# A change to a kernel

A Trainium2 kernel in raw Bass. Each change is traced through the code before it is run; then its result is given, and at the end why.

## The inputs

From the reference program:

~~~python
kernel_name = 'mk_recurrent_d1_jaxref_r8_0c49fc'
~~~

The reference program's inputs, by name, type and shape:

~~~text
L0_attn_x: float32 [2, 512, 512]
L0_attn_wq_a: float32 [192, 512]
L0_attn_q_norm_w: float32 [192]
L0_attn_wq_b: float32 [6144, 192]
L0_attn_wkv_a: float32 [128, 512]
L0_attn_kv_norm_w: float32 [64]
L0_attn_wkv_b: float32 [8192, 64]
L0_attn_wo: float32 [512, 4096]
L0_ffn_W_base: float32 [512, 512]
L0_ffn_b_base: float32 [512]
L0_ffn_W_router: float32 [8, 512]
L0_ffn_lora_A: float32 [8, 16, 512]
L0_ffn_lora_B: float32 [8, 512, 16]
~~~

## The kernel

This version passes the check below. Parts that the changes do not touch are left out, as marked.

~~~python
import concourse.bass as bass
from concourse import mybir
from contextlib import ExitStack
f32 = mybir.dt.float32
f32r = mybir.dt.float32r
f16 = mybir.dt.float16
bf16 = mybir.dt.bfloat16
u32 = mybir.dt.uint32
ALU = mybir.AluOpType
ACT = mybir.ActivationFunctionType
AX = mybir.AxisListType
P = 128
B, S, D = 2, 512, 512
NT = B * S // P
KD = D // P
NH, NOPE, ROPE, VD = 32, 128, 64, 128
QL, KL = 192, 64
NE, R = 8, 16
EPS_LN, EPS_RMS = 1e-5, 1e-6
LORA_SCALE = 32.0 / 16.0
NQ = S // P
GT = 2
HP = 2
NP = NH // HP
GP = 2
NI = NP // GP
UPI = GP * B * HP
NU = NI * UPI
SPI = UPI * NQ
NN = NU * NQ
OPI = GP * B
NO = NI * OPI
C1 = QL + KL + ROPE + NE * R + NE
cQ, cC, cK, cH, cL = 0, QL, QL + KL, QL + KL + ROPE, QL + KL + ROPE + NE * R
PS = 32768.0
MASKED = -1e37
GV = 2
LEAD = 3
PIECES = 4
NB = 4
CONSTS = 8
wQ = 0
wR = wQ + HP * 256
wK = wR + 2 * HP * ROPE
WAF = wK + HP * KL
wV = 0
wO = wV + HP * KL
WMF = wO + HP * D
def fillers(it, s):
    pair, qt = it * GP + s // 16, s % 4
    out = []
    if it == 0 and s == 0:
        out.append(("A", 1))
    if s % 16 == 12 and pair + 2 < NP:
        out.append(("A", pair + 2))
    if qt == 3 and UPI * it + s // 4 + AHEAD < NU:
        out.append(("q", UPI * it + s // 4 + AHEAD))
    if s in (4, 6) and it == 0:
        out.append(("HT", s // 2 - 2))
    if s in FFN_STEPS and it == 0:
        out.append(("ffn", FFN_STEPS.index(s)))
    if s in OUT_STEPS and (it or s >= SPI - 4):
        out.append(("out", NT * (it if s >= SPI - 4 else it - 1) + OUT_STEPS.index(s)))
    if s in M_STEPS:
        out.append(("M", GP * it + M_STEPS.index(s)))
    return out
AHEAD = 4
FFN_STEPS = [8, 9, 12, 13, 14, 16, 17, 20]
OUT_STEPS = [29, 30, 1, 5, 6, 9, 13, 14]
M_STEPS = [21, 22]
PV_STEP = 2
SWAP = [i ^ 1 for i in range(32)]
START = [("A", 0), ("q", 0), ("q", 1), ("q", 2), ("q", 3)]
DRAIN = [("out", NT * (NI - 1) + t) for t in range(2, NT)]
RING = {}
for _item in START + [i for it in range(NI) for s in range(SPI) for i in fillers(it, s)] + DRAIN:
    RING[_item] = len(RING)
ORDER = list(RING)
DR = {_item: _n + 1 for _n, _item in enumerate(i for i in ORDER if i[0] != "q")}
RPI = sum(len(fillers(1, s)) for s in range(SPI))
DPI = RPI - UPI
def first_block(n):
    return (n % NQ) * 2 if n % 2 else 0
BLOCKS = [2 * (1 + 2), 2 * (3 + 4)]
def W(it, value, rate):
    return value if isinstance(it, int) else it * rate + (value - rate)
def attention_kernel(nc, x, w1, wb, lbt, wp, qw, kvw, bb, cosq, sinq, cosk, sink, identd, maskd,
                     iotad, out):
    ctx = ExitStack()
    with ctx:
        def sb(name, shape, dt=f32):
            return ctx.enter_context(nc.sbuf_tensor(name, shape, dt))
        def sem(name):
            return ctx.enter_context(nc.semaphore(name))
        bank = [ctx.enter_context(nc.psum_tensor(f"bank{i}", [P, 512], f32)) for i in range(8)]
        sBank, tBank, oBank, scratch, rBank = bank[0:4], bank[2:4], bank[4], bank[5], bank[6:8]
        ident = sb("ident", [P, P])
        mask = sb("mask", [P, S], bf16)
        CQ = sb("CQ", [P, S])
        SQ = sb("SQ", [P, S])
        CK = sb("CK", [P, NQ, ROPE])
        SK = sb("SK", [P, NQ, ROPE])
        qwb = sb("qwb", [P, QL])
        kvwb = sb("kvwb", [P, KL])
        kvcol = sb("kvcol", [P, 1])
        kvs = sb("kvs", [P, 1])
        bbb = sb("bbb", [P, D])
        iota = sb("iota", [P, NE])
        lbT = sb("lbT", [P, D])
        kTh, kTl = sb("kTh", [P, B * S], f32r), sb("kTl", [P, B * S], f32r)
        ch, cl = sb("ch", [P, NT, KL], f16), sb("cl", [P, NT, KL], f16)
        R1, R2, R3 = (sb(f"R{i}", [P, B * S], f32r) for i in (1, 2, 3))
        gate = sb("gate", [P, NT, D])
        Wbuf = sb("Wbuf", [P, 2 * (WAF + WMF)])
        WA = [Wbuf[:, i * WAF:(i + 1) * WAF] for i in range(2)]
        WM = [Wbuf[:, 2 * WAF + i * WMF:2 * WAF + (i + 1) * WMF] for i in range(2)]
        with ExitStack() as early:
            wbh, wbl = (early.enter_context(nc.sbuf_tensor(n, [P, KD, D], f32r)) for n in ("wbh", "wbl"))
        acc = sb("acc", [P, NT, D])
        xTh, xTl = sb("xTh", [P, KD, B * S], f32r), sb("xTl", [P, KD, B * S], f32r)
        hwT = sb("hwT", [P, NT, P])
        w1raw = Wbuf[:, 0:KD * C1].rearrange("p (k c) -> p k c", k=KD)
        wbraw = Wbuf[:, KD * D:2 * KD * D].rearrange("p (k c) -> p k c", k=KD)
        QWh = [sb(f"QWh{i}", [P, 2, HP, P], f32r) for i in range(2)]
        QWl = [sb(f"QWl{i}", [P, 2, HP, P], f32r) for i in range(2)]
        q32 = [sb(f"q32_{i}", [P, S]) for i in range(2)]
        qs = [sb(f"qs{i}", [P, S]) for i in range(2)]
        PN = [sb(f"probsHL{i}", [P, BLOCKS[i % 2] * P], f16) for i in range(4)]
        PT = [[sb(f"probsT{i}_{j}", [P, BLOCKS[j], P], f16) for j in range(2)] for i in range(3)]
        nmax = sb("nmax", [P, 8])
        sums = sb("sums", [P, 8])
        rinv = sb("rinv", [P, 4, 2])
        s_x = [sem(f"x{t}") for t in range(NT)]
        s_const, s_kconst, s_wbd = sem("constants_loaded"), sem("latent_constants_loaded"), sem("wb_loaded")
        s_w1d = [sem(f"w1_half{i}_loaded") for i in range(2)]
        s_wa = [sem(f"query_weights{i}_loaded") for i in range(2)]
        s_wm = [sem(f"merge_weights{i}_loaded") for i in range(2)]
        s_w1h, s_w1l, s_wbh, s_wbl = sem("w1_high"), sem("w1_low"), sem("wb_high"), sem("wb_low")
        s_dv, s_sq = sem("vector_chain"), sem("sqrt_done")
        s_rms = sem("rms_done")
        s_varq, s_eps = sem("variance_ready"), sem("eps_set")
        s_xn, s_xt, s_xh, s_xl = sem("xn_ready"), sem("xT_psum"), sem("xT_high"), sem("xT_low")
        s_pr, s_prc = sem("proj_psum"), sem("proj_copied")
        s_id, s_cf, s_qn, s_qd, s_kc, s_ch = (sem("identity_loaded"), sem("latents_normed"), sem("qn_ready"),
                                              sem("qn_doubled"), sem("kc_ready"), sem("latents_high"))
        s_ms = sem("mean_squares_ready")
        s_qk, s_qkh, s_qkl = sem("kcqn_psum"), sem("kcqn_high"), sem("kcqn_low")
        s_pool = sem("gpsimd_chain")
        s_ed, s_ex = sem("router_gap_ready"), sem("router_exp")
        s_hw, s_wt = sem("lora_hidden_ready"), sem("expert_weights_ready")
        s_sig, s_g = sem("sigmoid_ready"), sem("gate_ready")
        s_full, s_drained = sem("filler_psum"), sem("filler_drained")
        s_hi = sem("filler_high")
        s_wrh, s_wr = sem("rope_weights_high"), sem("rope_weights_split")
        s_sw = [sem(f"q_swapped{i}") for i in range(AHEAD)]
        s_qc, s_qv, s_qa, s_qh, s_ql = sem("q_copied"), sem("q_sin"), sem("q_roped"), sem("q_high"), sem("q_low")
        s_S, s_max, s_exp = sem("scores"), sem("row_max"), sem("row_exp")
        s_ph, s_pl = sem("probs_high"), sem("probs_low")
        s_T = [sem(f"probs_transposed{i}") for i in range(4)]
        s_rc, s_ri = sem("row_sums_inverted"), sem("row_scales_ready")
        s_PV, s_oh, s_o = sem("latent_out"), sem("latent_out_high"), sem("latent_out_split")
        s_acc0 = sem("acc_zeroed")
        s_fin, s_fm, s_fx, s_xr, s_out = (sem("attn_out_final"), sem("gated"), sem("residual_added"),
                                          sem("x_reloaded"), sem("stored"))
        s_last = sem("last_tile_done")
        s_base, s_based = sem("base_psum"), sem("base_drained")
        def unit_of(n):
            return n // NQ
        def turned(ob, h):
            return PT[ob % 2 if h == 0 else 2]
        start_ctx = ExitStack()
        def st(name, shape, dt=f32):
            return start_ctx.enter_context(nc.sbuf_tensor(name, shape, dt))
        w1h, w1l = st("w1h", [P, KD, C1], f32r), st("w1l", [P, KD, C1], f32r)
        xin = [st(f"xin{i}", [P, D]) for i in range(4)]
        xn = [st(f"xn{i}", [P, D]) for i in range(2)]
        pr = st("pr", [P, NT, C1])
        qn = st("qn", [P, NT, 256])
        kc = st("kc", [P, NT, KL + ROPE])
        eps = st("eps", [P, 1])
        early_root = st("early_root", [P, 1])
        stats = st("stats", [P, NT, 6])
        mv = st("mv", [P, NT, 2])
        rstd = st("rstd", [P, NT])
        ms = st("ms", [P, NT, 2])
        cf = st("cf", [P, NT, KL])
        t2 = st("t2", [P, NT, ROPE])
        top = st("top", [P, NT, 8])
        topi = st("topi", [P, NT, 8], u32)
        idx = st("idx", [P, NT, 2])
        gap = st("gap", [P, NT])
        eg = st("eg", [P, NT])
        p12 = st("p12", [P, 2, NT])
        oh = st("oh", [P, 2, NT, NE])
        kvw_s = st("kvw_s", [P, KL])
        hw = st("hw", [P, NT, NE * R])
        start_ctx.close()
        q32 += [sb(f"q32_{i}", [P, S]) for i in range(2, AHEAD)]
        qs += [sb(f"qs{i}", [P, S]) for i in range(2, AHEAD)]
        qh = [sb(f"qh{i}", [P, S], f32r) for i in range(4)]
        ql = [sb(f"ql{i}", [P, S], f32r) for i in range(4)]
        OTh, OTl = sb("OTh", [P, GP, B * S], f32r), sb("OTl", [P, GP, B * S], f32r)
        Mh, Ml = sb("Mh", [P, GP, D], f32r), sb("Ml", [P, GP, D], f32r)
        sig = [t[:, :] for t in q32 + qs]
        block = ctx.enter_context(nc.Block())
        x_t = x.rearrange("b (q p) d -> p (b q) d", p=P)
        out_t = out.rearrange("b (q p) d -> p (b q) d", p=P)
        xres = [Wbuf[:, t * D:(t + 1) * D] for t in range(NT)]
        @block.sync
        def _(sp):
            def load_x(t):
                if t >= 4:
                    sp.wait_ge(s_xn, t - 3)
                sp.dma_start(xin[t % 4][:, :], x_t[:, t, :]).then_inc(s_x[t], 16)
            for t in range(4):
                load_x(t)
            sp.dma_start(CK[:, :, :], cosk).then_inc(s_kconst, 16)
            sp.dma_start(SK[:, :, :], sink).then_inc(s_kconst, 16)
            sp.dma_start(qwb[:, :], qw.partition_broadcast(P)).then_inc(s_kconst, 16)
            sp.dma_start(kvwb[:, :], kvw.partition_broadcast(P)).then_inc(s_kconst, 16)
            sp.dma_start(wbraw, wb).then_inc(s_wbd, 16)
            for t in range(4, NT):
                load_x(t)
            def load(p, which, j):
                if which == "A":
                    c, n = j * WAF // PIECES, WAF // PIECES
                    sp.dma_start(WA[p % 2][:, c:c + n], wp[p, :, c:c + n]).then_inc(s_wa[p % 2], 16)
                else:
                    c, n = j * WMF // PIECES, WMF // PIECES
                    sp.dma_start(WM[p % 2][:, c:c + n], wp[p, :, WAF + c:WAF + c + n]).then_inc(s_wm[p % 2], 16)
            def load_all(p, which):
                for j in range(PIECES):
                    load(p, which, j)
            sp.wait_ge(s_w1l, 2)
            load_all(0, "A")
            for dst, src in ((CQ, cosq), (SQ, sinq), (mask, maskd), (iota, iotad), (lbT, lbt)):
                sp.dma_start(dst[:], src).then_inc(s_const, 16)
            sp.dma_start(bbb[:, :], bb.partition_broadcast(P)).then_inc(s_const, 16)
            for h in range(HP):
                sp.dma_start(kvcol[h * KL:(h + 1) * KL, :], kvw.rearrange("(c a) -> c a", a=1)).then_inc(s_const, 16)
            load_all(1, "A")
            sp.wait_ge(s_wbl, KD)
            load_all(0, "M")
            load_all(1, "M")
            sp.wait_ge(s_drained, DR["A", 0])
            sp.wait_ge(s_wr, 1)
            load_all(2, "A")
            def swap(u):
                i = u % AHEAD
                sp.wait_ge(s_qc, u + 1)
                sp.dma_start(qs[i][KL:P:2, :], q32[i][KL + 1:P:2, :]).then_inc(s_sw[i], 16)
                sp.dma_start(qs[i][KL + 1:P:2, :], q32[i][KL:P:2, :]).then_inc(s_sw[i], 16)
            def transpose_probs(m):
                ob, h = m // 4, (m // 2) % 2
                free = ob - 1 if h == 0 else ob
                sp.wait_ge(s_pl, 2 * m + 2)
                if free >= 1:
                    sp.wait_ge(s_PV, free)
                sp.dma_start_transpose(turned(ob, h)[m % 2][:, :, :], PN[m % 4][:, :]).then_inc(s_T[m % 4], 16)
            for n in range(NN):
                if n % 2 == 0:
                    transpose_probs(n // 2)
                for kind, p in fillers(n // SPI, n % SPI):
                    if kind == "q":
                        swap(p)
                for j in range(PIECES):
                    g = n - 3 - j
                    for kind, p in fillers(g // SPI, g % SPI) if g >= 0 else ():
                        if kind in ("A", "M") and p + 2 < NP:
                            if j == 0:
                                sp.wait_ge(s_drained, DR[kind, p])
                                if kind == "A":
                                    sp.wait_ge(s_wr, p + 1)
                            load(p + 2, kind, j)
            sp.wait_ge(s_drained, DR["M", NP - 1])
            sp.dma_start(Wbuf[:, :].rearrange("p (t d) -> p t d", t=NT), x_t).then_inc(s_xr, 16)
            for t in range(NT):
                if t < NT - 1:
                    sp.wait_ge(s_fx, t + 1)
                else:
                    sp.wait_ge(s_last, 1)
                sp.dma_start(out_t[:, t, :], acc[:, t, :]).then_inc(s_out, 16)
            sp.wait_ge(s_out, 16 * NT)
        @block.tensor
        def _(pe):
            pe.wait_ge(s_id, 16)
            three = ((0, 0), (0, 1), (1, 0))
            def x_transposes(t):
                pe.wait_ge(s_xn, t + 1)
                if t >= 2:
                    pe.wait_ge(s_xl, t - 1)
                for k in range(KD):
                    mm = pe.transpose(bank[t % 2][:, k * P:(k + 1) * P], xn[t % 2][:, k * P:(k + 1) * P], ident[:, :])
                mm.then_inc(s_xt, 1)
            def project(t):
                pe.wait_ge(s_xl, t + 1)
                if t >= 2:
                    pe.wait_ge(s_prc, t - 1)
                n, tok = 0, slice(t * P, (t + 1) * P)
                for k in range(KD):
                    if t == 0 and k % 2 == 0:
                        pe.wait_ge(s_w1l, k // 2 + 1)
                    for a, b in three:
# ... lines 304 to 307 left out
            def key_query_transposes(t):
                if t % GT == 0:
                    g = t // GT
                    pe.wait_ge(s_kc, g + 1)
                    pe.wait_ge(s_qn, g + 1)
                    pe.wait_ge(s_qd, g + 1)
                if t >= 2:
                    pe.wait_ge(s_qkl, t - 1)
                for j, src in enumerate((kc[:, t, :], qn[:, t, 0:P], qn[:, t, P:2 * P])):
                    mm = pe.transpose(bank[4 + t % 2][:, j * P:(j + 1) * P], src, ident[:, :])
                mm.then_inc(s_qk, 1)
            def ring_slot(it, item):
                r = RING[item]
                if r >= 2:
                    kind, i = ORDER[r - 2]
                    if kind == "q":
                        pe.wait_ge(s_qc, W(it, i + 1, UPI))
                    else:
                        pe.wait_ge(s_drained, W(it, DR[kind, i], DPI))
                return rBank[r % 2]
            def absorb(it, p):
                dst = ring_slot(it, ("A", p))
                pe.wait_ge(s_wa[p % 2], W(it, 16 * PIECES * (p // 2 + 1), 16 * PIECES * GP // 2))
                w = WA[p % 2]
                for c in range(2):
                    for h in range(HP):
                        o = (c * HP + h) * KL
                        mm = pe.matmul(dst[:, o:o + KL], w[:, wQ + h * 256 + c * P:wQ + h * 256 + (c + 1) * P],
                                       w[:, wK + h * KL:wK + (h + 1) * KL], start=True, stop=True)
                mm.then_inc(s_full, 1)
            def query(it, u):
                p, b, h = u // 4, (u // 2) % 2, u % 2
                dst = ring_slot(it, ("q", u))
                if u % 4 == 0:
                    pe.wait_ge(s_drained, W(it, DR["A", p], DPI))
                    pe.wait_ge(s_wr, W(it, p + 1, GP))
                h_, l_ = QWh[p % 2], QWl[p % 2]
                cols = slice(b * S, (b + 1) * S)
                work = ((h_, 0, R1), (h_, 0, R2), (l_, 0, R1), (h_, 1, R3), (l_, 1, R3))
                for n, (w, c, r) in enumerate(work):
                    mm = pe.matmul(dst[:, :], w[:, c, h, :], r[:, cols], start=(n == 0), stop=(n == 4))
                mm.then_inc(s_full, 1)
            def merge(it, p):
                dst = ring_slot(it, ("M", p))
                pe.wait_ge(s_wm[p % 2], W(it, 16 * PIECES * (p // 2 + 1), 16 * PIECES * GP // 2))
                w = WM[p % 2]
                for h in range(HP):
                    mm = pe.matmul(dst[h * KL:(h + 1) * KL, :], w[:, wV + h * KL:wV + (h + 1) * KL],
                                   w[:, wO + h * D:wO + (h + 1) * D], start=True, stop=True)
                mm.then_inc(s_full, 1)
            def out_project(it, ot):
                g, t = ot // NT, ot % NT
                dst = ring_slot(it, ("out", ot))
                if t % NQ == 0:
                    pe.wait_ge(s_o, W(it, OPI * (g + 1) - 1 + t // NQ, OPI))
                n = 0
                for j in range(GP):
                    for a, b in three:
                        mm = pe.matmul(dst[:, :], (OTh, OTl)[a][:, j, t * P:(t + 1) * P], (Mh, Ml)[b][:, j, :],
                                       start=(n == 0), stop=(n == 3 * GP - 1))
                        n += 1
                mm.then_inc(s_full, 1)
            def lora_transposes(it, g):
                dst = ring_slot(it, ("HT", g))
                pe.wait_ge(s_hw, 1)
                for j in range(4):
                    mm = pe.transpose(dst[:, j * P:(j + 1) * P], hw[:, 4 * g + j, :], ident[:, :])
                mm.then_inc(s_full, 1)
            def base_products(dst, t, last):
                n, tok = 0, slice(t * P, (t + 1) * P)
                for k in range(KD):
                    for a, b in three:
                        mm = pe.matmul(dst[:, :], (xTh, xTl)[a][:, k, tok], (wbh, wbl)[b][:, k, :],
                                       start=(n == 0), stop=(last and n == 3 * KD - 1))
                        n += 1
                return mm
            def base(t):
                if t == 0:
                    pe.wait_ge(s_wbl, KD)
                    pe.wait_ge(s_prc, NT)
                if t >= 2:
                    pe.wait_ge(s_based, t - 1)
                base_products(tBank[t % 2], t, True).then_inc(s_base, 1)
            def linear(it, t):
                dst = ring_slot(it, ("ffn", t))
                if t == 0:
                    pe.wait_ge(s_drained, DR["HT", 1])
                if t >= NB:
                    base_products(dst, t, False)
                pe.matmul(dst[:, :], hwT[:, t, :], lbT[:, :], start=(t < NB), stop=True).then_inc(s_full, 1)
            fill = {"HT": lora_transposes, "ffn": linear, "A": absorb, "q": query, "M": merge, "out": out_project}
            def scores(it, n):
                u, qt = unit_of(n), n % NQ
# ... lines 401 to 410 left out
                mm.then_inc(s_S, 1)
            def times_latents(it, ob):
                b = ob % B
                for j in range(4):
                    pe.wait_ge(s_T[j], W(it, 16 * (ob + 1), 16 * OPI))
                if ob >= 1:
                    pe.wait_ge(s_o, W(it, ob, OPI))
                for half in range(2):
                    q0 = 2 * half
                    for k in range(q0 + 2):
                        c0 = q0 if k <= q0 else q0 + 1
                        for n, (low, c) in enumerate(((0, ch), (0, cl), (1, ch))):
                            first, second = low * (q0 + 1) + k, 2 * (q0 + 1) + low * (q0 + 2) + k
                            for h in range(HP):
                                src = turned(ob, h)[half]
                                cols = src[:, first:second + 1:second - first, :] if k <= q0 else src[:, second, :]
                                mm = pe.matmul(oBank[h * KL:(h + 1) * KL, c0 * P:(q0 + 2) * P],
                                               c[:, b * NQ + k, :], cols, start=(k == 0 and n == 0),
                                               stop=(k == q0 + 1 and n == 2))
                mm.then_inc(s_PV, 1)
            x_transposes(0)
# ... lines 432 to 434 left out
                project(t)
                if t == 3:
                    key_query_transposes(0)
                    key_query_transposes(1)
                if t == 4:
                    absorb(0, 0)
                if t == 5:
                    key_query_transposes(2)
                    key_query_transposes(3)
                if t == 6:
                    pe.wait_ge(s_qkl, NQ)
                    query(0, 0)
            query(0, 1)
            base(0)
            key_query_transposes(4)
            key_query_transposes(5)
            base(1)
            key_query_transposes(6)
            key_query_transposes(7)
            base(2)
            def step(it, k, s):
                n = SPI * k + s
                if n + LEAD < NN:
                    scores(it, n + LEAD)
                for kind, i in fillers(k, s):
                    fill[kind](it, i)
                if s % 8 == PV_STEP and n > 8:
                    times_latents(it, n // 8 - 1)
            pe.wait_ge(s_xl, NT)
            pe.wait_ge(s_prc, NT)
            pe.wait_ge(s_const, 16 * CONSTS)
            pe.wait_ge(s_qkl, NT)
            scores(0, 0)
            scores(0, 1)
            query(0, 2)
            query(0, 3)
            base(3)
            pe.wait_ge(s_based, NB)
            scores(0, 2)
            for s in range(SPI):
                step(0, 0, s)
            with pe.Fori(1, NI - 1) as i:
                for s in range(SPI):
                    step(i, 1, s)
            for s in range(SPI):
                step(NI - 1, NI - 1, s)
            for j, (kind, i) in enumerate(DRAIN):
                if j == 2:
                    times_latents(0, NO - 1)
                fill[kind](0, i)
        @block.scalar
        def _(act):
            act.dma_start(ident[:, :], identd).then_inc(s_id, 16)
            for i in range(2):
                act.dma_start(w1raw[:, 2 * i:2 * i + 2, :], w1[:, 2 * i:2 * i + 2, :]).then_inc(s_w1d[i], 16)
            def high_x(t):
                act.wait_ge(s_xt, t + 1)
                act.activation(xTh[:, :, t * P:(t + 1) * P], bank[t % 2][:, :].rearrange("p (k t) -> p k t", k=KD),
                               ACT.Copy).then_inc(s_xh, 1)
            def copy_projection(t):
                act.wait_ge(s_pr, t + 1)
                act.activation(pr[:, t, :], bank[2 + t % 2][:, 0:C1], ACT.Copy).then_inc(s_prc, 1)
            def root(t):
                act.wait_ge(s_varq, t + 1)
                act.activation(rstd[:, t:t + 1], mv[:, t, 1:2], ACT.Sqrt, bias=eps[:, 0:1]).then_inc(s_sq, 1)
            def high_w1(i):
                act.wait_ge(s_w1d[i], 16)
                act.activation(w1h[:, 2 * i:2 * i + 2, :], w1raw[:, 2 * i:2 * i + 2, :], ACT.Copy).then_inc(s_w1h, 1)
            def rms_roots(g):
                act.wait_ge(s_ms, g + 1)
                act.activation(ms[:, g * GT:(g + 1) * GT, :], ms[:, g * GT:(g + 1) * GT, :], ACT.Sqrt).then_inc(s_rms, 1)
            def copies(g):
                ts = slice(g * GT, (g + 1) * GT)
                act.wait_ge(s_cf, g + 1)
                act.activation(ch[:, ts, :], cf[:, ts, :], ACT.Copy).then_inc(s_ch, 1)
                act.wait_ge(s_qn, g + 1)
                act.activation(qn[:, ts, QL:256], qn[:, ts, P:QL], ACT.Copy).then_inc(s_qd, 1)
            def high_kq(t):
                act.wait_ge(s_qk, t + 1)
                src = bank[4 + t % 2]
                for j, dst in enumerate((kTh, R1, R3)):
                    c = act.activation(dst[:, t * P:(t + 1) * P], src[:, j * P:(j + 1) * P], ACT.Copy)
                c.then_inc(s_qkh, 1)
            def high(it, item):
                kind, i = item
                r = RING[item]
                src = rBank[r % 2]
                if kind == "A":
                    act.wait_ge(s_full, W(it, r + 1, RPI))
                    act.activation(QWh[i % 2][:, :, :, 0:KL], src[:, 0:4 * KL].rearrange("p (c h k) -> p c h k", c=2, h=2),
                                   ACT.Copy).then_inc(s_hi, 1)
                if kind == "q":
                    act.wait_ge(s_full, W(it, r + 1, RPI))
                    if i >= AHEAD:
                        act.wait_ge(s_ql, W(it, i - AHEAD + 1, UPI))
                    act.activation(q32[i % AHEAD][:, :], src[:, :], ACT.Copy).then_inc(s_qc, 1)
                if kind == "M":
                    act.wait_ge(s_full, W(it, r + 1, RPI))
                    act.activation(Mh[:, i % GP, :], src[:, :], ACT.Identity, scale=kvs[:, 0:1]).then_inc(s_hi, 1)
            def high_latent_out(it, ob):
                act.wait_ge(s_PV, W(it, ob + 1, OPI))
                act.activation(OTh[:, (ob // B) % GP, (ob % B) * S:(ob % B + 1) * S], oBank[:, :], ACT.Copy)\
                   .then_inc(s_oh, 1)
            def high_rope_weights(it, p):
                act.wait_ge(s_wa[p % 2], W(it, 16 * PIECES * (p // 2 + 1), 16 * PIECES * GP // 2))
                if p >= 2:
                    act.wait_ge(s_full, W(it, RING["q", 4 * p - 5] + 1, RPI))
                act.activation(QWh[p % 2][:, :, :, KL:P],
                               WA[p % 2][:, wR:wR + 4 * ROPE].rearrange("p (c h k) -> p c h k", c=2, h=2),
                               ACT.Copy).then_inc(s_wrh, 1)
            def high_query(it, u):
                act.wait_ge(s_qa, W(it, u + 1, UPI))
                if u >= 4:
                    act.wait_ge(s_S, W(it, NQ * (u - 3), SPI))
                act.activation(qh[u % 4][:, :], q32[u % AHEAD][:, :], ACT.Copy).then_inc(s_qh, 1)
            def exps(it, n):
                w = (n % NQ + 1) * P
                act.wait_ge(s_max, W(it, n + 1, SPI))
                act.activation(sBank[n % 4][:, 0:w], sBank[n % 4][:, 0:w], ACT.Exp, bias=nmax[:, n % 8:n % 8 + 1],
                               scale=-1.0, accum_out=sums[:, n % 8:n % 8 + 1])\
                   .then_inc(s_exp, 1)
            def high_probs(it, n):
                w = (n % NQ + 1) * P
                f = first_block(n) * P
                act.wait_ge(s_exp, W(it, n + 1, SPI))
                act.wait_ge(s_ri, W(it, n // 2 + 1, SPI // 2))
                if n >= 8:
                    act.wait_ge(s_T[n // 2 % 4], W(it, 16 * (n // 8), 16 * SPI // 8))
                act.activation(PN[n // 2 % 4][:, f:f + w], sBank[n % 4][:, 0:w], ACT.Identity,
                               scale=rinv[:, n // 2 % 4, n % 2:n % 2 + 1]).then_inc(s_ph, 1)
            def high_wb(i):
                act.activation(wbh[:, 2 * i:2 * i + 2, :], wbraw[:, 2 * i:2 * i + 2, :], ACT.Copy).then_inc(s_wbh, 1)
# ... lines 567 to 602 left out
            def step(it, k, s):
                n = SPI * k + s
                if n + 2 < NN:
                    exps(it, n + 2)
                for kind, i in fillers(k, s):
                    if kind == "A":
                        high_rope_weights(it, i)
                for item in fillers(k, s - 1) if s else ():
                    if item[0] != "q":
                        high(it, item)
                if s % 8 == PV_STEP + 1 and n > 8:
                    high_latent_out(it, n // 8 - 1)
                if n + 1 < NN:
                    high_probs(it, n + 1)
                for item in fillers(k, s):
                    if item[0] == "q":
                        high(it, item)
                if s % 4 == 1 and UPI * k + s // 4 + 2 < NU:
                    high_query(it, UPI * k + s // 4 + 2)
            exps(0, 0)
            exps(0, 1)
            high_probs(0, 0)
            for s in range(SPI):
                step(0, 0, s)
            with act.Fori(1, NI - 1) as i:
                for s in range(SPI):
                    step(i, 1, s)
            def sigmoid(t):
                act.activation(sig[t], gate[:, t, :], ACT.Sigmoid).then_inc(s_sig, 1)
            for s in range(SPI):
                step(NI - 1, NI - 1, s)
                if s >= SPI - 2:
                    for t in range(NT)[2 * (s - SPI + 2):(2 if s < SPI - 1 else NT)]:
                        sigmoid(t)
            high_latent_out(0, NO - 1)
        @block.gpsimd
        def _(pool):
            chain = [0]
            def link(ins):
                chain[0] += 1
                ins.then_inc(s_pool, 1)
                pool.wait_ge(s_pool, chain[0])
            def rope_weights(it, p):
                pool.wait_ge(s_wrh, W(it, p + 1, GP))
                raw = WA[p % 2][:, wR:wR + 4 * ROPE].rearrange("p (c h k) -> p c h k", c=2, h=2)
                hi, lo = QWh[p % 2][:, :, :, KL:P], QWl[p % 2][:, :, :, KL:P]
                pool.tensor_tensor(lo, raw, hi.bitcast(f32), ALU.subtract).then_inc(s_wr, 1)
            def rope(it, u):
                i = u % AHEAD
                pool.wait_ge(s_ql, W(it, u, UPI))
                if u % 4 == 3 and u // 4 + 1 < NP:
                    pool.wait_ge(s_wr, W(it, (u + 1) // 4 + 1, GP))
                pool.wait_ge(s_sw[i], W(it, 32 * (u // AHEAD), 32 * UPI // AHEAD))
                pool.tensor_tensor(q32[i][KL:P, :], q32[i][KL:P, :], CQ[KL:P, :], ALU.mult)
                pool.tensor_tensor(qs[i][KL:P, :], qs[i][KL:P, :], SQ[KL:P, :], ALU.mult).then_inc(s_qv, 1)
                pool.wait_ge(s_qv, W(it, u + 1, UPI))
                pool.tensor_tensor(q32[i][KL:P, :], q32[i][KL:P, :], qs[i][KL:P, :], ALU.add).then_inc(s_qa, 1)
                low_query(it, u)
            def keys(g):
                ts, qs_ = slice(g * GT, (g + 1) * GT), slice(g * GT % NQ, g * GT % NQ + GT)
                pool.wait_ge(s_prc, (g + 1) * GT)
                xk = pr[:, ts, cK:cK + ROPE]
                xe = xk.rearrange("p t (j a) -> p t j a", a=2)
                se = SK[:, qs_, :].rearrange("p t (j a) -> p t j a", a=2)
                te = t2[:, ts, :].rearrange("p t (j a) -> p t j a", a=2)
                pool.tensor_tensor(kc[:, ts, KL:], xk, CK[:, qs_, :], ALU.mult)
                pool.tensor_tensor(te[:, :, :, 0], xe[:, :, :, 1], se[:, :, :, 0], ALU.mult)
                link(pool.tensor_tensor(te[:, :, :, 1], xe[:, :, :, 0], se[:, :, :, 1], ALU.mult))
                pool.tensor_tensor(kc[:, ts, KL:], kc[:, ts, KL:], t2[:, ts, :], ALU.add)
                pool.wait_ge(s_cf, g + 1)
                pool.tensor_tensor(kc[:, ts, 0:KL], cf[:, ts, :], kvw_s[:, :].unsqueeze(1).to_broadcast([P, GT, KL]),
                                   ALU.mult).then_inc(s_kc, 1)
                pool.wait_ge(s_ch, g + 1)
                link(pool.tensor_tensor(cl[:, ts, :], cf[:, ts, :], ch[:, ts, :], ALU.subtract))
            def low_query(it, u):
                pool.wait_ge(s_qh, W(it, u + 1, UPI))
                pool.tensor_tensor(ql[u % 4][:, :], q32[u % AHEAD][:, :], qh[u % 4][:, :].bitcast(f32), ALU.subtract)\
                    .then_inc(s_ql, 1)
            def finish_rope(u):
                i = u % AHEAD
                if u == 1:
                    pool.wait_ge(s_ql, 1)
                if u == 2:
                    pool.wait_ge(s_hw, 1)
                pool.wait_ge(s_qc, u + 1)
                pool.tensor_tensor(qs[i][KL:P, :], qs[i][KL:P, :], SQ[KL:P, :], ALU.mult).then_inc(s_qv, 1)
                pool.wait_ge(s_qv, u + 1)
                pool.tensor_tensor(q32[i][KL:P, :], q32[i][KL:P, :], qs[i][KL:P, :], ALU.add).then_inc(s_qa, 1)
                pool.wait_ge(s_qa, u + 1)
            pool.memset(eps[:, :], EPS_LN).then_inc(s_eps, 1)
            pool.wait_ge(s_kconst, 16 * 4)
            link(pool.tensor_scalar(kvw_s[:, :], kvwb[:, :], -float(NOPE + ROPE) ** -0.5, 1.0, ALU.mult, ALU.mult))
            for t in range(NT - 1):
                if t in (0, 1, 3, 5):
                    k = (0, 1, 3, 5).index(t)
                    pool.wait_ge(s_wbh, k // 2 + 1)
                    pool.tensor_tensor(wbl[:, k, :], wbraw[:, k, :], wbh[:, k, :].bitcast(f32), ALU.subtract)\
                        .then_inc(s_wbl, 1)
                if t in (2, 4, 6):
# ... lines 702 to 715 left out
            def step(it, k, s):
                if k == 0 and s in (1, 4):
                    low_query(it, 2 + s // 4)
                for kind, i in fillers(k, s - 1) if s else fillers(k - 1, SPI - 1) if k else ():
                    if kind == "q":
                        rope(it, i)
                for kind, i in fillers(k, s):
                    if kind == "A":
                        rope_weights(it, i)
            for s in range(SPI):
                step(0, 0, s)
            with pool.Fori(1, NI - 1) as i:
                for s in range(SPI):
                    step(i, 1, s)
            for s in range(SPI):
                step(NI - 1, NI - 1, s)
            for t in range(NT - GV):
                pool.wait_ge(s_sig, t + 1)
# ... lines 734 to 739 left out
        def _(dve):
            chain = [0]
            def link(ins):
                chain[0] += 1
                ins.then_inc(s_dv, 1)
                dve.wait_ge(s_dv, chain[0])
            def variance(t):
                dve.wait_ge(s_x[t], 16)
                link(dve.bn_stats(stats[:, t, :], xin[t % 4][:, :]))
                dve.bn_aggr(mv[:, t, :], stats[:, t, :]).then_inc(s_varq, 1)
            def normalise(t):
                dve.wait_ge(s_sq, t + 1)
                link(dve.reciprocal(rstd[:, t:t + 1], rstd[:, t:t + 1]))
                if t >= 2:
                    dve.wait_ge(s_xt, t - 1)
                dve.tensor_scalar(xn[t % 2][:, :], xin[t % 4][:, :], mv[:, t, 0:1], rstd[:, t:t + 1],
                                  ALU.subtract, ALU.mult).then_inc(s_xn, 1)
            def low_x(t):
                dve.wait_ge(s_xh, t + 1)
                tok = slice(t * P, (t + 1) * P)
                dve.tensor_tensor(xTl[:, :, tok], bank[t % 2][:, :].rearrange("p (k t) -> p k t", k=KD),
                                  xTh[:, :, tok].bitcast(f32), ALU.subtract).then_inc(s_xl, 1)
            def squares(t):
                dve.wait_ge(s_prc, t + 1)
                dve.tensor_tensor_reduce(qn[:, t, 0:QL], pr[:, t, cQ:cQ + QL], pr[:, t, cQ:cQ + QL], 1.0 / QL, EPS_RMS,
                                         ALU.mult, ALU.add, ms[:, t, 0:1])
                ins = dve.tensor_tensor_reduce(cf[:, t, :], pr[:, t, cC:cC + KL], pr[:, t, cC:cC + KL], 1.0 / KL, EPS_RMS,
                                               ALU.mult, ALU.add, ms[:, t, 1:2])
                if t % GT == GT - 1:
                    ins.then_inc(s_ms, 1)
            def latents(g):
                ts = slice(g * GT, (g + 1) * GT)
                dve.wait_ge(s_rms, g + 1)
                link(dve.reciprocal(ms[:, ts, :], ms[:, ts, :]))
                for t in range(g * GT, (g + 1) * GT):
                    ins = dve.tensor_scalar(cf[:, t, :], pr[:, t, cC:cC + KL], ms[:, t, 1:2], None, ALU.mult)
                ins.then_inc(s_cf, 1)
                for t in range(g * GT, (g + 1) * GT):
                    ins = dve.scalar_tensor_tensor(out=qn[:, t, 0:QL], in0=pr[:, t, cQ:cQ + QL], scalar=ms[:, t, 0:1],
                                                   in1=qwb[:, :], op0=ALU.mult, op1=ALU.mult)
                ins.then_inc(s_qn, 1)
            def low_w1(i):
                dve.wait_ge(s_w1h, i + 1)
                dve.tensor_tensor(w1l[:, 2 * i:2 * i + 2, :], w1raw[:, 2 * i:2 * i + 2, :],
                                  w1h[:, 2 * i:2 * i + 2, :].bitcast(f32), ALU.subtract).then_inc(s_w1l, 1)
            def low_kq(t):
                dve.wait_ge(s_qkh, t + 1)
                src = bank[4 + t % 2]
                c = slice(t * P, (t + 1) * P)
                dve.tensor_tensor(kTl[:, c], src[:, 0:P], kTh[:, c].bitcast(f32), ALU.subtract)
                dve.tensor_tensor(R2[:, c], src[:, P:2 * P], R1[:, c].bitcast(f32), ALU.subtract)
                dve.tensor_tensor(R3[KL:P, c], src[KL:P, 2 * P:3 * P], R3[KL:P, c].bitcast(f32), ALU.subtract)\
                   .then_inc(s_qkl, 1)
            def drain(it, item):
                kind, i = item
                r = RING[item]
                src = rBank[r % 2]
                if kind == "A":
                    dve.wait_ge(s_hi, W(it, HI[item] + 1, HPI))
                    dst = QWh[i % 2][:, :, :, 0:KL]
                    dve.tensor_tensor(QWl[i % 2][:, :, :, 0:KL], src[:, 0:4 * KL].rearrange("p (c h k) -> p c h k", c=2, h=2),
                                      dst.bitcast(f32), ALU.subtract).then_inc(s_drained, 1)
                if kind == "M":
                    dve.wait_ge(s_hi, W(it, HI[item] + 1, HPI))
                    dve.scalar_tensor_tensor(out=Ml[:, i % GP, :], in0=src[:, :], scalar=kvs[:, 0:1],
                                             in1=Mh[:, i % GP, :].bitcast(f32), op0=ALU.mult, op1=ALU.subtract)\
                       .then_inc(s_drained, 1)
                if kind == "HT":
                    dve.wait_ge(s_full, r + 1)
                    dve.tensor_copy(hwT[:, 4 * i:4 * i + 4, :], src[:, :].rearrange("p (t c) -> p t c", t=4))\
                       .then_inc(s_drained, 1)
                if kind == "ffn":
                    dve.wait_ge(s_full, r + 1)
                    dve.tensor_tensor(gate[:, i, :], src[:, :], gate[:, i, :] if i < NB else bbb[:, :], ALU.add)\
                       .then_inc(s_drained, 1)
                if kind == "out":
                    t = i % NT
                    dve.wait_ge(s_full, W(it, r + 1, RPI))
                    if i < NT:
                        dve.wait_ge(s_acc0, t + 1)
                    dve.tensor_tensor(acc[:, t, :], acc[:, t, :], src[:, :], ALU.add).then_inc(s_drained, 1)
            def first_rope(u):
                i, src = u % AHEAD, rBank[RING["q", u] % 2]
                dve.wait_ge(s_full, RING["q", u] + 1)
                dve.stream_shuffle(qs[i][KL:P, :], src[KL:P, :], SWAP)
                dve.tensor_tensor(q32[i][:, :], src[:, :], CQ[:, :], ALU.mult).then_inc(s_qc, 1)
            def drain_base(t):
                dve.wait_ge(s_base, t + 1)
                dve.tensor_tensor(gate[:, t, :], tBank[t % 2][:, :], bbb[:, :], ALU.add).then_inc(s_based, 1)
# ... lines 829 to 883 left out
            def row_max(it, n):
                w = (n % NQ + 1) * P
                dve.wait_ge(s_S, W(it, n + 1, SPI))
                dve.tensor_tensor_reduce(sBank[n % 4][:, 0:w], sBank[n % 4][:, 0:w], mask[:, S - w:S], 1.0, -MASKED,
                                         ALU.add, ALU.min, nmax[:, n % 8:n % 8 + 1]).then_inc(s_max, 1)
            def low_probs(it, n):
                w = (n % NQ + 1) * P
                dve.wait_ge(s_ph, W(it, n + 1, SPI))
                dst, f = PN[n // 2 % 4], first_block(n) * P
                dve.scalar_tensor_tensor(out=dst[:, f + w:f + 2 * w], in0=sBank[n % 4][:, 0:w],
                                         scalar=rinv[:, n // 2 % 4, n % 2:n % 2 + 1],
                                         in1=dst[:, f:f + w], op0=ALU.mult, op1=ALU.subtract).then_inc(s_pl, 1)
            def row_scales(it, m):
                dve.wait_ge(s_exp, W(it, 2 * m + 2, SPI))
                dve.reciprocal(scratch[:, 2 * m % 8:2 * m % 8 + 2], sums[:, 2 * m % 8:2 * m % 8 + 2]).then_inc(s_rc, 1)
                dve.wait_ge(s_rc, W(it, m + 1, SPI // 2))
                dve.tensor_scalar(rinv[:, m % 4, :], scratch[:, 2 * m % 8:2 * m % 8 + 2], PS, None, ALU.mult).then_inc(s_ri, 1)
            def low_latent_out(it, ob):
                dve.wait_ge(s_oh, W(it, ob + 1, OPI))
                j, c = (ob // B) % GP, slice((ob % B) * S, (ob % B + 1) * S)
                dve.tensor_tensor(OTl[:, j, c], oBank[:, :], OTh[:, j, c].bitcast(f32), ALU.subtract)\
                   .then_inc(s_o, 1)
            def step(it, k, s):
                n = SPI * k + s
                if n % 2 == 0:
                    low_probs(it, n)
                if n % 2 and n + 1 < NN:
                    row_scales(it, (n + 1) // 2)
                if n + LEAD < NN:
                    row_max(it, n + LEAD)
                for item in fillers(k, s - 1) if s else ():
                    drain(it, item)
                if s % 8 == PV_STEP + 1 and n > 8:
                    low_latent_out(it, n // 8 - 1)
                if n % 2 == 0:
                    low_probs(it, n + 1)
            row_max(0, 0)
            row_max(0, 1)
            drain_base(2)
            first_rope(2)
            first_rope(3)
            drain_base(3)
            row_max(0, 2)
            row_scales(0, 0)
            for s in range(SPI):
                step(0, 0, s)
                if 22 <= s < 22 + NT:
                    dve.memset(acc[:, s - 22, :], 0.0).then_inc(s_acc0, 1)
            for k in range(1, NI):
                for s in range(SPI):
                    step(k, k, s)
            def apply_gate(t):
                dve.wait_ge(s_drained, DR["out", NT * (NI - 1) + t])
                if t < NT - GV:
                    dve.wait_ge(s_g, t + 1)
                dve.tensor_tensor(acc[:, t, :], acc[:, t, :], gate[:, t, :], ALU.mult).then_inc(s_fm, 1)
            for j, item in enumerate(DRAIN):
                drain(0, item)
                if j == 1:
                    low_latent_out(0, NO - 1)
                apply_gate(j)
                if j == 1:
                    for t in range(NT - GV, NT):
                        dve.wait_ge(s_sig, t + 1)
                        ins = dve.tensor_tensor(gate[:, t, :], gate[:, t, :], sig[t], ALU.mult)
                    link(ins)
            apply_gate(NT - 2)
            apply_gate(NT - 1)
            dve.wait_ge(s_fm, NT)
            dve.wait_ge(s_xr, 16)
            dve.tensor_tensor(acc[:, NT - 1, :], acc[:, NT - 1, :], xres[NT - 1], ALU.add).then_inc(s_last, 1)
HI = {}
for _item in RING:
    if _item[0] in ("A", "M"):
        HI[_item] = len(HI)
HPI = 2 * GP
_OUTS = [((B, S, D), "float32")]
def _tables():
    import numpy as np
    freqs = (1.0 / 10000.0 ** (np.arange(0, ROPE, 2, dtype=np.float32) / np.float32(ROPE))).astype(np.float32)
    ang = np.outer(np.arange(S, dtype=np.float32), freqs).astype(np.float32)
    cos, sin = np.cos(ang).astype(np.float32), np.sin(ang).astype(np.float32)
    c2 = np.repeat(cos, 2, axis=1)
    s2 = np.stack([-sin, sin], axis=-1).reshape(S, ROPE)
    scale = np.float32(-float(NOPE + ROPE) ** -0.5)
    cosq = np.concatenate([np.ones((KL, S), np.float32), c2.T], axis=0)
    sinq = np.concatenate([np.zeros((KL, S), np.float32), s2.T], axis=0)
    cosk = (c2 * scale).reshape(NQ, P, ROPE).transpose(1, 0, 2)
    sink = (s2 * scale).reshape(NQ, P, ROPE).transpose(1, 0, 2)
    mask = np.concatenate([np.zeros((P, S - P), np.float32), np.triu(np.full((P, P), -MASKED, np.float32), 1)], axis=1)
    return cosq, sinq, cosk, sink, np.eye(P, dtype=np.float32), mask, np.tile(np.arange(NE, dtype=np.float32), (P, 1))
def kernel(**inputs):
    import numpy as np
    import ml_dtypes
    import concourse.bacc as _bacc
    from concourse.bass_utils import run_bass_kernel_spmd as _run
    a = {k.replace("L0_attn_", "").replace("L0_ffn_", ""): np.asarray(v) for k, v in inputs.items()}
    def by_rows(w):
        return w.reshape(KD, P, -1).transpose(1, 0, 2)
    w1 = by_rows(np.concatenate([a["wq_a"].T, a["wkv_a"].T, a["lora_A"].reshape(NE * R, D).T, a["W_router"].T], axis=1))
    wb = by_rows(a["W_base"].T)
    lbt = a["lora_B"].transpose(0, 2, 1).reshape(NE * R, D)
    wqb = a["wq_b"].reshape(NP, HP, NOPE + ROPE, QL)
    nope = wqb[:, :, :NOPE, :].transpose(0, 2, 1, 3)
    nope = np.concatenate([nope, nope[..., P:QL]], axis=-1).reshape(NP, P, HP * 256)
    rope = wqb[:, :, NOPE:, :].transpose(0, 3, 1, 2)
    rope = np.stack([rope[:, 0:P], np.concatenate([rope[:, P:QL], rope[:, P:QL]], axis=1)], axis=2)
    rope = rope.reshape(NP, P, 2 * HP * ROPE)
    wkv = a["wkv_b"].reshape(NP, HP, 2, P, KL).transpose(0, 3, 2, 1, 4).reshape(NP, P, 2 * HP * KL)
    wo = a["wo"].T.reshape(NP, HP, VD, D).transpose(0, 2, 1, 3).reshape(NP, P, HP * D)
    wp = np.concatenate([nope, rope, wkv, wo], axis=-1)
    cosq, sinq, cosk, sink, ident, mask, iota = _tables()
    arrays_in = [a["x"], w1, wb, lbt, wp, a["q_norm_w"], a["kv_norm_w"], a["b_base"], cosq, sinq, cosk, sink,
                 ident, mask.astype(ml_dtypes.bfloat16), iota]
# ... lines 998 to 1001 left out
    for name, v in zip(names, arrays_in):
        v = np.ascontiguousarray(v)
        arrays[f"in_{name}"] = v
        args.append(nc.dram_tensor(f"in_{name}", v.shape, mybir.dt.from_np(v.dtype), kind="ExternalInput").ap())
    args.append(nc.dram_tensor("out_0", _OUTS[0][0], f32, kind="ExternalOutput").ap())
    attention_kernel(nc, *args)
    r = _run(nc, [arrays], core_ids=[0])
    return r.results[0]["out_0"]
~~~

## The check

Each version is built for the chip and then run in the instruction-level simulator with its race detector on. The run must end, and the outputs must be finite and agree with the reference within bounds. A version can fail by a data race, a semaphore race, a deadlock, NaN or inf, wrong values, a read of memory that it has not written, or a refusal by the build. The simulator fills memory that was never written with NaN and refuses most reads of bytes that still belong to an earlier tile. The race detector takes semaphore waits and drains, with what follows from them, as order. Queue order serves between TensorE's matmuls and transposes, except in the row-tile case below; on another engine it does not order a compute instruction's write after an earlier compute instruction's read, whatever the distance. It also counts as data races, when nothing orders them, two engines on one PSUM bank and 32-partition quadrant, reads included; two matmuls from different row tiles of one tiling mode into one bank and quadrant; and two Pool instructions in which different Q7 cores both read or both write the same 16 partitions, the cores being counted from each operand's start partition. A wait on an engine's compute instruction covers its earlier compute instructions. Most reads of SBUF or PSUM bytes last written under another tensor's name are refused, padding included.

## Change 1, to the kernel above

~~~diff
--- before.py
+++ after.py
@@ -51,27 +51,27 @@
     out = []
     if it == 0 and s == 0:
         out.append(("A", 1))
-    if s % 16 == 12 and pair + 2 < NP:
+    if s % 16 == 8 and pair + 2 < NP:
         out.append(("A", pair + 2))
     if qt == 3 and UPI * it + s // 4 + AHEAD < NU:
         out.append(("q", UPI * it + s // 4 + AHEAD))
-    if s in (4, 6) and it == 0:
-        out.append(("HT", s // 2 - 2))
+    if s in (4, 5) and it == 0:
+        out.append(("HT", s - 4))
     if s in FFN_STEPS and it == 0:
         out.append(("ffn", FFN_STEPS.index(s)))
-    if s in OUT_STEPS and (it or s >= SPI - 4):
-        out.append(("out", NT * (it if s >= SPI - 4 else it - 1) + OUT_STEPS.index(s)))
+    if s in OUT_STEPS and (it or s >= SPI - 2):
+        out.append(("out", NT * (it if s >= SPI - 2 else it - 1) + OUT_STEPS.index(s)))
     if s in M_STEPS:
         out.append(("M", GP * it + M_STEPS.index(s)))
     return out
 AHEAD = 4
-FFN_STEPS = [8, 9, 12, 13, 14, 16, 17, 20]
-OUT_STEPS = [29, 30, 1, 5, 6, 9, 13, 14]
+FFN_STEPS = [8, 10, 12, 13, 14, 16, 18, 20]
+OUT_STEPS = [30, 2, 5, 6, 10, 13, 16, 18]
 M_STEPS = [21, 22]
-PV_STEP = 2
+PV_STEP = 4
 SWAP = [i ^ 1 for i in range(32)]
 START = [("A", 0), ("q", 0), ("q", 1), ("q", 2), ("q", 3)]
-DRAIN = [("out", NT * (NI - 1) + t) for t in range(2, NT)]
+DRAIN = [("out", NT * (NI - 1) + t) for t in range(1, NT)]
 RING = {}
 for _item in START + [i for it in range(NI) for s in range(SPI) for i in fillers(it, s)] + DRAIN:
     RING[_item] = len(RING)
@@ -167,7 +167,7 @@
         def unit_of(n):
             return n // NQ
         def turned(ob, h):
-            return PT[ob % 2 if h == 0 else 2]
+            return PT[2 * h + ob % 2]
         start_ctx = ExitStack()
         def st(name, shape, dt=f32):
             return start_ctx.enter_context(nc.sbuf_tensor(name, shape, dt))
@@ -199,6 +199,7 @@
         qs += [sb(f"qs{i}", [P, S]) for i in range(2, AHEAD)]
         qh = [sb(f"qh{i}", [P, S], f32r) for i in range(4)]
         ql = [sb(f"ql{i}", [P, S], f32r) for i in range(4)]
+        PT.append([sb(f"probsT3_{j}", [P, BLOCKS[j], P], f16) for j in range(2)])
         OTh, OTl = sb("OTh", [P, GP, B * S], f32r), sb("OTl", [P, GP, B * S], f32r)
         Mh, Ml = sb("Mh", [P, GP, D], f32r), sb("Ml", [P, GP, D], f32r)
         sig = [t[:, :] for t in q32 + qs]
@@ -252,7 +253,7 @@
                 sp.dma_start(qs[i][KL + 1:P:2, :], q32[i][KL:P:2, :]).then_inc(s_sw[i], 16)
             def transpose_probs(m):
                 ob, h = m // 4, (m // 2) % 2
-                free = ob - 1 if h == 0 else ob
+                free = ob - 1
                 sp.wait_ge(s_pl, 2 * m + 2)
                 if free >= 1:
                     sp.wait_ge(s_PV, free)
@@ -479,7 +480,7 @@
             for s in range(SPI):
                 step(NI - 1, NI - 1, s)
             for j, (kind, i) in enumerate(DRAIN):
-                if j == 2:
+                if j == 3:
                     times_latents(0, NO - 1)
                 fill[kind](0, i)
         @block.scalar
@@ -650,8 +651,8 @@
             def rope(it, u):
                 i = u % AHEAD
                 pool.wait_ge(s_ql, W(it, u, UPI))
-                if u % 4 == 3 and u // 4 + 1 < NP:
-                    pool.wait_ge(s_wr, W(it, (u + 1) // 4 + 1, GP))
+                if u % 4 == 2 and u // 4 + 1 < NP:
+                    pool.wait_ge(s_wr, W(it, u // 4 + 2, GP))
                 pool.wait_ge(s_sw[i], W(it, 32 * (u // AHEAD), 32 * UPI // AHEAD))
                 pool.tensor_tensor(q32[i][KL:P, :], q32[i][KL:P, :], CQ[KL:P, :], ALU.mult)
                 pool.tensor_tensor(qs[i][KL:P, :], qs[i][KL:P, :], SQ[KL:P, :], ALU.mult).then_inc(s_qv, 1)
@@ -939,15 +940,14 @@
                 dve.tensor_tensor(acc[:, t, :], acc[:, t, :], gate[:, t, :], ALU.mult).then_inc(s_fm, 1)
             for j, item in enumerate(DRAIN):
                 drain(0, item)
-                if j == 1:
+                if j == 2:
                     low_latent_out(0, NO - 1)
                 apply_gate(j)
-                if j == 1:
+                if j == 2:
                     for t in range(NT - GV, NT):
                         dve.wait_ge(s_sig, t + 1)
                         ins = dve.tensor_tensor(gate[:, t, :], gate[:, t, :], sig[t], ALU.mult)
                     link(ins)
-            apply_gate(NT - 2)
             apply_gate(NT - 1)
             dve.wait_ge(s_fm, NT)
             dve.wait_ge(s_xr, 16)
~~~

### Trace

1. The diff in order:
 - A moves from steps 12/28 to 8/24.
 - HT moves from 4/6 to 4/5.
 - Out keeps one tile (step 30) in its own iteration. The tail test becomes `SPI - 2`.
 - FFN_STEPS and OUT_STEPS change.
 - PV_STEP goes from 2 to 4.
 - DRAIN holds 7 items (t=1..7).
 - `turned` uses four PT sets.
 - PT[3] is allocated after `ql`, which shifts OTh, OTl, Mh and Ml.
 - `free = ob - 1` for both halves.
 - PE runs the last `times_latents` at j=3.
 - The Pool `s_wr` wait moves from u%4==3 to u%4==2.
 - The DVE tail shifts to j==2 and one `apply_gate` is removed.

2. Ring, iteration 0: A1@0, q@3, HT0@4, HT1@5, q@7, A2@8, ffn0@8, ffn1@10, q@11, ffn2@12, ffn3@13, ffn4@14, q@15, ffn5@16, ffn6@18, q@19, ffn7@20, M0@21, M1@22, q@23, A3@24, q@27, out0@30, q@31. That is 24 items, so with START iteration 1 begins at r=29. Iterations 1..6 each hold 8 q, 2 A, 2 M and 8 out, so RPI=20 and DPI=12. RPI is even, so `rBank[r % 2]` keeps its bank in the loop.

3. Do the templates of k=1 hold for it=2..6? out@2 has predecessor out@30 of the previous iteration, and q@3 has q@31. Both tails have the same order. DR["A",3] to DR["A",5] spans out@30, seven outs, A4, two M and A5, which is 12. RING["q",11] is 28, and the next iteration's counterpart is 48. HI advances four per iteration in order A, M, M, A. The `W` values are linear.

4. Can PE wait for a drain that sits behind PE itself? An item of step s is drained at DVE step s+1, after `row_max` of n+1+LEAD, whose scores PE issues before that step's fillers. Some of the tightest cases follow.
 - ffn0@8 needs q@7, copied by ACT at the end of step 7.
 - ffn4@14 needs ffn2@12, drained at 13.
 - M1@22 needs ffn7@20, drained at 21.
 - q@23 needs M0, drained at 22.
 - A@24 needs M1, drained at 23.
 - HT1@5 needs q4@3, copied at 3.
 - In the loop, q@7 needs out@5 and A@8 needs out@6, drained at 6 and 7.
 No cycle appears. The scores body is partly left out, but its place in the step is printed.

5. Does A@8 overwrite weights still read? `high_rope_weights` waits for `RING["q", 4 * p - 5] + 1`. For p=2it+2 that is q 8it+3, filled at step 31 of the previous iteration. For p=2it+3 it is q 8it+7, filled at step 15, before 24. The nope half is written after `s_full` of A, which PE signals after those queries. The Trainium skill's TensorE page states that matmuls complete in program order, so this closes.
 The consumers come later: q 8it+8 at step 19, and q 8it+12 at step 3 of the next iteration. SP reloads at n=s+3 after `s_drained` and `s_wr`, by which time PE and Pool have read WA.

6. Pool: `rope` works from partition 64 while `rope_weights` starts at 0, so the Q7 cores must be separated. At step 8 Pool runs rope(8it+5), ending in `low_query`, then rope_weights(2it+2). The next rope is u=8it+6 at step 12, with u%4==2, waiting for s_wr >= 2it+3, which that instruction supplies. At step 24 rope_weights(2it+3) is followed by u=8it+10 at step 28, waiting for 2it+4. The old residue 3 would have left that neighbour unguarded; residue 2 matches.
 A wait ahead of its producer would hang, but both producers are issued four steps earlier. In iteration 7, u=60..63 skip it through `u // 4 + 1 < NP`. In iteration 0, rope_weights(1)@0 is covered for rope(4) by `s_ql >= 4`. The other direction closes because `low_query` waits on `s_qh`, which follows `s_qa`.

7. PT buffers: h=0 uses sets 0/1 and h=1 uses 2/3, by ob parity. The previous tenant is ob-2, whose `s_PV` value is ob-1, exactly `free`. For ob=2, h=1 the wait is 1, the read of ob 0. Can `s_T` counts mix? `high_probs` for n>=8 waits for 16*(n//8) before rewriting PN, so DMA m has landed before m+4 issues. All transposes stay on SP's queue, one stream.

8. Space and aliasing in the region reused after `start_ctx.close()`: old contents end near 63840 bytes. The new ones are 24576 through ql, PT3 to 29696, OTh to 37888, OTl to 46080, Mh to 50176 and Ml to 54272, so there is no growth. PT3 lies on the end of xn and on pr tiles 0 and 1. Its first write is m=6 at n=12, with no `s_PV` wait. Is pr idle? SP waits for `s_pl >= 14`, a DVE increment at step 12. DVE by then has passed `low_kq`, hence Pool's `keys` reads via `s_kc`, PE and ACT, and PE's xn reads via `s_xt` and ACT's `s_xh`.
 Lines 829–883 are left out, but the printed waits carry this. Ml over kc, mv and a little of cf is first written at step 22, after later Pool work (`s_ql`) reached PE. hw lies above 59744 and is untouched. PT3 is read only after its full transposes.

9. PV at step 4: ob=4it+2 is computed at step 28 and split at DVE step 29, giving s_o=4it+3. out t=0@30 waits for exactly 4it+3. ob=4it+3 is done at steps 4/5 of the next iteration, and t=4@10 waits for 4it+4.
 Reuse: outs 0..3 end at step 6, before ob 4it+4 at step 12. Outs 4..7 end at step 18, before ob 4it+5 at step 20. In both, `s_PV` follows those reads in PE order. M is rewritten from step 21, after the last out at 18.
 In iteration 7, out 56 has r-2 = M14 only. Is M15 drained? Its `s_o >= 31` comes from DVE step 29, after drain(M15) at step 23, so it is.

10. acc reuses wbh/wbl. The memsets start at step 22, after DVE drained ffn7 at step 21, PE's last read. out0 drains at step 31 with `s_acc0 >= 1` met, and the rest drain in iteration 1.

11. Tail: PE fills t=1,2,3, then runs `times_latents(31)`, then t=4, which waits for s_o >= 32. DVE drains t=3 at j=2 and then runs `low_latent_out(31)`. ACT's `high_latent_out` comes after the sigmoids, which wait on nothing here. `apply_gate` runs 0..6 in the loop and 7 after, eight increments of `s_fm`. At j, tile j was drained one item earlier and the `s_drained` wait names it. Gates 6 and 7 are multiplied at j=2 and linked, before use at j=6.

12. No unclosed fault remains. The riskiest new access is the first PT3 transpose onto pr and xn bytes, closed by `sp.wait_ge(s_pl, 2 * m + 2)` with its DVE history. The Pool neighbour pair is closed by the moved `s_wr` wait. The hidden lines leave some doubt; the forecast is a pass.

Verdict before the run: it passes the check (chance of passing: 87 in 100).

### Result

The version passed the check. It also gave the right result on a Trainium2 chip.

## Why change 1 passed

A near version failed with a data race:

~~~text
RaceCondition: Serialization hazard (Pool instruction with Q7 core 4 reading SBUF partitions 64-79 then Pool instruction with Q7 core 0 reading SBUF partitions 64-79): the earlier instruction is Pool instruction #59 and engine Pool is only synchronized with Pool instructions through #58 when the current instruction issues; two Q7 cores both reading, or both writing, the same 16 SBUF partitions at the same time can corrupt data and hang the Pool engine (seen on trn2 hardware). Make the Pool engine wait for the earlier instruction's completion before it issues the current one.
Earlier instruction:
[cut]
~~~

From that version to this one:

~~~diff
--- before.py
+++ after.py
@@ -652,6 +652,6 @@
                 i = u % AHEAD
                 pool.wait_ge(s_ql, W(it, u, UPI))
-                if u % 4 == 3 and u // 4 + 1 < NP:
-                    pool.wait_ge(s_wr, W(it, (u + 1) // 4 + 1, GP))
+                if u % 4 == 2 and u // 4 + 1 < NP:
+                    pool.wait_ge(s_wr, W(it, u // 4 + 2, GP))
                 pool.wait_ge(s_sw[i], W(it, 32 * (u // AHEAD), 32 * UPI // AHEAD))
                 pool.tensor_tensor(q32[i][KL:P, :], q32[i][KL:P, :], CQ[KL:P, :], ALU.mult)
~~~

The change could most easily have broken on Pool. `rope` works on `q32[i][KL:P, :]`, start partition 64, while `rope_weights` starts at 0. So partitions 64–79 belong to Q7 core 4 in one and core 0 in the other. The message states the deciding rule: Pool must wait for the earlier instruction before issuing the later one.

With A at steps 8 and 24, Pool issues `rope_weights(2it+2)` after `rope(8it+5)`. The next rope, at step 12, is u = 8it+6, residue 2. Its wait `W(it, u // 4 + 2, GP)` asks for 2it+3, which that `rope_weights` supplies. At step 28, u = 8it+10 asks for 2it+4. The wait on `s_ql` alone reaches only `low_query(u - 1)`, issued before `rope_weights`.

The near version kept residue 3, so nothing made Pool wait between the two. Its message shows core 4 then core 0 reading partitions 64–79, with Pool synchronized only through the instruction before. The pair is not named; it is likely `rope_weights(2)` and `rope(6)`. The earlier passing kernel, with A at steps 12 and 28, had u = 8it+7 and 8it+11 next, both residue 3, so the old wait fitted there.

The trace in hindsight. Step 6 decided it: it matched residue 2 to the ropes at steps 12 and 28 and said residue 3 "would have left that neighbour unguarded", which the near version's message bears out. The counts recompute: 24 items in iteration 0, r=29, RPI=20, DPI=12, and the region offsets 24576, 29696 and 54272. Step 8 inferred that the old buffers were idle although lines 829–883 are left out, and step 4 placed `scores` without its body. The pass, also seen on the chip, settles those doubts for the version run.

To carry over. When a filler moves to another step, find which Pool instruction now follows it; if their start partitions differ, check that the completion wait sits on that instruction's index and asks for a value already produced.
